# A change to a kernel

A Trainium2 kernel in raw Bass. Each change is traced through the code before it is run; then its result is given, and at the end why.

## The inputs

From the reference program:

~~~python
kernel_name = 'mk_lm_tower_d1_tok_ids2048_r4_e46c6d'
~~~

The reference program's inputs, by name, type and shape:

~~~text
x: int32 [16, 256]
L0_tok_emb_table: float32 [128, 512]
L0_tok_norm_weight: float32 [512]
L0_tok_proj_weight: float32 [512, 512]
L0_attn_Wq: float32 [512, 512]
L0_attn_Wk: float32 [512, 512]
L0_attn_Wv: float32 [512, 512]
L0_attn_Wo: float32 [512, 512]
L0_attn_gamma: float32 [32]
L0_attn_beta: float32 [32]
L0_ffn_SU_ug: float32 [512]
L0_ffn_SU_dp: float32 [2048]
L0_ffn_Wscale_ug: float32 [4096]
L0_ffn_Wscale_dp: float32 [512]
L0_ffn_W_up: float32 [2048, 512]
L0_ffn_W_gate: float32 [2048, 512]
L0_ffn_W_down: float32 [512, 2048]
~~~

## The kernel

This version passes the check below. Parts that the changes do not touch are left out, as marked.

~~~python
from contextlib import ExitStack
import concourse.bass as bass
from concourse import mybir
ALU = mybir.AluOpType
ACT = mybir.ActivationFunctionType
AX = mybir.AxisListType
F32 = mybir.dt.float32
F16 = mybir.dt.float16
I32 = mybir.dt.int32
# ... lines 10 to 34 stand in the diff
    BATCH, SEQ = x.shape
    DH = gamma.shape[0]
    H = D // DH
    INTER = w_up.shape[0]
    DC = D // P
    FT = INTER // P
    T = 512
    NB = BATCH * SEQ // T
    QUADS = H // 4
    GROUPS = 2 * INTER // 512
    GU_UNITS = GROUPS * DC
# ... lines 46 to 54 left out
    with ctx:
# ... lines 56 to 59 left out
        h_table = nc.dram_tensor("h_table", [VOCAB, D], F32, kind="Internal").ap()
        wgu = sb("wgu", [P, 2, GROUPS, DC, 512], F16)
        wd = sb("wd", [P, 2, FT, D], F16)
        att = sb("att", [P, 2, H, P], F16)
        val = sb("val", [P, 2, H, DH + 1], F16)
        wo_t = sb("wo_t", [P, 2, DC, D], F16)
# ... lines 66 to 71 left out
        xT = sb("xT", [P, 2, DC, T], F16)
        h1 = sb("h1", [P, 2, 4, D])
        oT = sb("oT", [P, 2, QUADS, T], F16)
        prod = sb("prod", [P, 2, T])
        p16 = sb("p16", [P, 2, 4, T], F16)
# ... lines 77 to 85 left out
        a32 = sb("a32", [P, T])
# ... lines 87 to 95 left out
        su_u = sb("su_u", [P, DC])
# ... lines 97 to 101 left out
        vn = sb("vn", [P, 16])
# ... lines 103 to 110 left out
        v_diag, gu_diag, d_diag = [x.rearrange("p (a b) -> p a b", a=4) for x in
                                   (late[:, 1024:1536], a32[:, :], prod[:, 0, :])]
        gu_diags = [gu_diag, v_diag]
        ss, rn, rnp, inv = [late[:, 1792 + 32 * i:1824 + 32 * i] for i in range(4)]
        ebound, einv, su_e, ssd, st4, red = [late[:, 1920 + 16 * i:1936 + 16 * i] for i in range(6)]
# ... lines 116 to 124 stand in the diff
        qk = d32[:, 5120:6144]
        qk2 = d32[:, 6144:7168]
# ... lines 127 to 139 stand in the diff
        PICK = banks[4:6]
        COUNT = banks[7]
# ... lines 142 to 148 stand in the diff
        feat_ready score_ready a_sq a_hi a_lo v_hi v_lo wo_hi wo_lo wo_scale
        wv_sq wv_ss wv_diag wo_sq pow_asked pow_given qk_turned qk_copied
        gu_ss gu_rn gu_pow gu_diag mixA_dve mixA_pool mixB_dve mixB_pool
        su_ready turned turned_copied hada_ready w_hi w_lo
# ... lines 153 to 158 left out
        S = {n: sem(n) for n in names}
# ... lines 160 to 162 left out
        def _(sp):
            nc.sync.dma_start(emb_s, emb).then_inc(S["e_land"], 16)
# ... lines 165 to 173 stand in the diff
                src = (w_gate if g < GROUPS // 2 else w_up)[512 * (g % (GROUPS // 2)):512 * (g % (GROUPS // 2)) + 512, :]
                nc.sync.dma_start(raw[g % 3].rearrange("p (a b) -> p a b", a=4),
                                  src.rearrange("(c p) d -> p c d", p=P)).then_inc(S[f"gu_land{g % 3}"], 16)
            def down_load(dt):
                if dt == 0:
                    sp.wait_ge(S["score_ready"], 1)
                    sp.wait_ge(S["feat_ready"], 1)
                    sp.wait_ge(S["v_lo"], 2)
                    sp.wait_ge(S["h_stored"], 16)
# ... lines 183 to 185 left out
                nc.sync.dma_start(down_path[dt][0], w_down[dt * P:(dt + 1) * P, :]).then_inc(S[f"d_land{dt}"], 16)
            for g in range(3):
# ... lines 188 to 202 stand in the diff
                nc.sync.dma_start(ids_b[:, :], x_rows[bass.ds(n, 1), :].broadcast_to([P, T])).then_inc(S["ids_land"], 16)
            def load_ids_columns(n):
                sp.wait_ge(S["c_land"], 16)
# ... lines 206 to 208 left out
            def block_io(b, n):
                for m in range(4):
# ... lines 211 to 214 left out
                    sp.wait_ge(S["c_land"], 16)
# ... lines 216 to 230 left out
        def _(pool):
# ... lines 232 to 241 left out
            def gu_mix(g, st):
                src, dst = (raw[g % 3], mixed) if st == 0 else (mixed, raw[g % 3])
                v, t = [x.rearrange("p (q a b) -> p q a b", a=2, b=P << st) for x in (src, dst)]
                if st == 0:
                    pool.wait_ge(S["gu_land%d" % (g % 3)], 16 * (g // 3 + 1))
                    if g:
                        pool.wait_ge(S["mixB_dve"], g)
                        pool.wait_ge(S["mixB_pool"], g)
                else:
                    pool.wait_ge(S["gu_rn"], g + 1)
                    pool.wait_ge(S["mixA_dve"], g + 1)
                    pool.wait_ge(S["mixA_pool"], g + 1)
                nc.gpsimd.tensor_tensor(part(t[:, :, 1, :]), part(v[:, :, 0, :]), part(v[:, :, 1, :]), ALU.subtract)\
                    .then_inc(S["mixA_pool" if st == 0 else "mixB_pool"], 1)
                if st == 1:
                    power(rn[:, 4 * g:4 * g + 4], ss[:, 4 * g:4 * g + 4]).then_inc(S["gu_pow"], 1)
            pool.wait_ge(S["pow_asked"], 1)
            power(stat[:, 1:2], stat[:, 0:1]).then_inc(S["pow_given"], 1)
            pool.wait_ge(S["wv_ss"], 1)
            power(vn[:, 4:8], vn[:, 0:4]).then_inc(S["wv_diag"], 1)
            pool.wait_ge(S["pow_asked"], 2)
            power(stat[:, 3:4], stat[:, 2:3]).then_inc(S["pow_given"], 1)
            pool.wait_ge(S["pow_asked"], 3)
            power(stat[:, 5:6], stat[:, 4:5]).then_inc(S["pow_given"], 1)
            pool.wait_ge(S["wo_scale"], 1)
            link(nc.gpsimd.partition_all_reduce(red[:, 0:1], st4[:, 4:5], P, bass.bass_isa.ReduceOp.add))
            nc.gpsimd.partition_all_reduce(red[:, 1:2], st4[:, 5:6], P, bass.bass_isa.ReduceOp.max)\
# ... lines 269 to 279 stand in the diff
                    pool.wait_ge(S[f"d_land{dt}"], 16)
                if st == 1:
# ... lines 282 to 287 left out
                if (dt, st) == (3, 3):
                    pool.wait_ge(S["mixB_dve"], GROUPS)
                    pool.wait_ge(S["mixB_pool"], GROUPS)
# ... lines 291 to 293 left out
            def down_scale(step):
                if step == 0:
                    pool.wait_ge(S["e_ready"], 1)
                    link(nc.gpsimd.partition_all_reduce(red[:, 4:5], st4[:, 8:9], P, bass.bass_isa.ReduceOp.add))
                    nc.gpsimd.partition_all_reduce(red[:, 5:6], st4[:, 9:10], P, bass.bass_isa.ReduceOp.max)\
                        .then_inc(S["e_reduced"], 1)
                else:
# ... lines 301 to 314 stand in the diff
                    nc.gpsimd.tensor_tensor(p16[:, 1, h % 4, :], prod[:, h % 2, :], p16[:, 0, h % 4, :], ALU.subtract)\
                        .then_inc(S["pl_done"], 1)
            def attend(n, s):
                if s in SUMS_AT:
                    q = SUMS_AT.index(s)
                    pool.wait_ge(S["oh_done"], QUADS * n + q + 1)
                    nc.gpsimd.tensor_tensor(o16[:, 1, :], wide[:, :], o16[:, 0, :], ALU.subtract)\
                        .then_inc(S["ol_done"], 1)
                if s in ROWS_AT:
                    m = ROWS_AT.index(s)
                    pool.wait_ge(S["h_stored"], 16)
                    pool.wait_ge(S["o_flipped"], QUADS * n + QUADS)
# ... lines 327 to 357 left out
        def _(dve):
# ... lines 359 to 369 left out
            def gu_mix(g, st):
                src, dst = (raw[g % 3], mixed) if st == 0 else (mixed, raw[g % 3])
                v, t = [x.rearrange("p (q a b) -> p q a b", a=2, b=P << st) for x in (src, dst)]
                if st == 0:
                    dve.wait_ge(S["gu_land%d" % (g % 3)], 16 * (g // 3 + 1))
                    if g:
                        dve.wait_ge(S["mixB_dve"], g)
                        dve.wait_ge(S["mixB_pool"], g)
                    butterfly(t, v, S["mixA_dve"])
                else:
                    c = slice(4 * g, 4 * g + 4)
                    dve.wait_ge(S["gu_ss"], 4 * g + 4)
                    nc.vector.tensor_scalar(ss[:, c], ss[:, c], TINY, None, ALU.max).then_inc(S["gu_rn"], 1)
                    dve.wait_ge(S["mixA_dve"], g + 1)
                    dve.wait_ge(S["mixA_pool"], g + 1)
                    butterfly(t, v, S["mixB_dve"])
            def gu_scale(g):
                c = slice(4 * g, 4 * g + 4)
                dve.wait_ge(S["gu_pow"], g + 1)
                link(power_of_two(rnp[:, c], rn[:, c]))
                nc.vector.reciprocal(inv[:, c], rnp[:, c])
                if g > 1:
                    dve.wait_ge(S["turned"], 4 * (g - 1))
                elif g == 1:
                    dve.wait_ge(S["t_ready"], 16)
# ... lines 395 to 400 stand in the diff
            nc.vector.scalar_tensor_tensor(embn, emb_s, stat[:, 1:2], nw_b, ALU.mult, ALU.mult).then_inc(S["emb_n"], 1)
            dve.wait_ge(S["wv_sq"], 4)
            nc.vector.tensor_scalar(vn[:, 0:4], vn[:, 12:16], TINY, None, ALU.max).then_inc(S["wv_ss"], 1)
            dve.wait_ge(S["wv_diag"], 1)
            link(power_of_two(vn[:, 4:8], vn[:, 4:8]))
            link(nc.vector.reciprocal(vn[:, 8:12], vn[:, 4:8]))
            dve.wait_ge(S["c_land"], 16)
            for rt in range(DC):
                last = nc.vector.tensor_scalar(v_diag[:, rt, :], ident, vn[:, 4 + rt:5 + rt], None, ALU.mult)
            last.then_inc(S["wv_diag"], 1)
# ... lines 411 to 417 stand in the diff
            nc.vector.tensor_scalar(stat[:, 4:5], mv[:, 1:2], 1e-5, None, ALU.add).then_inc(S["pow_asked"], 1)
            dve.wait_ge(S["pow_given"], 3)
            nc.vector.tensor_scalar(x1, h_tok, mv[:, 0:1], stat[:, 5:6], ALU.subtract, ALU.mult).then_inc(S["x1_ready"], 1)
            dve.wait_ge(S["wo_sq"], 4)
            nc.vector.reduce_sum(st4[:, 4:5], st4[:, 0:4], AX.X)
            nc.vector.reduce_max(st4[:, 5:6], vn[:, 8:12], AX.X).then_inc(S["wo_scale"], 1)
            dve.wait_ge(S["wo_scale"], 2)
            link(nc.vector.tensor_tensor(red[:, 2:3], red[:, 1:2], red[:, 1:2], ALU.mult))
            nc.vector.scalar_tensor_tensor(red[:, 2:3], red[:, 0:1], TINY, red[:, 2:3], ALU.max, ALU.mult).then_inc(S["wo_scale"], 1)
            dve.wait_ge(S["wo_scale"], 4)
            link(power_of_two(gl[:, 2:3], red[:, 3:4]))
            link(nc.vector.tensor_scalar(vn[:, 0:4], vn[:, 8:12], gl[:, 2:3], 2.0 ** 15, ALU.mult, ALU.mult))
            link(nc.vector.reciprocal(gl[:, 4:5], gl[:, 2:3]))
# ... lines 431 to 438 stand in the diff
            def heads(v, n=2 * H):
# ... lines 440 to 476 stand in the diff
                link(nc.vector.tensor_scalar(ebound.bitcast(U32), ebound.bitcast(U32), 0x7FFFFFFF, None, ALU.bitwise_and))
                link(nc.vector.scalar_tensor_tensor(ebound, inv[:, 0:FT], float(D), ebound, ALU.mult, ALU.mult))
                link(nc.vector.tensor_tensor(ebound, inv[:, FT:2 * FT], ebound, ALU.mult))
# ... lines 480 to 500 left out
            def down_scale(step):
                if step == 0:
                    dve.wait_ge(S["d_ss"], 4 * DC)
                    link(nc.vector.reduce_sum(st4[:, 12:16], ssd.rearrange("p (a b) -> p a b", b=4), AX.X))
                    for _ in range(2):
                        link(nc.vector.tensor_tensor(st4[:, 12:16], st4[:, 12:16], ws_d[:, :], ALU.mult))
                    nc.vector.reduce_sum(st4[:, 8:9], st4[:, 12:16], AX.X)
                    nc.vector.reduce_max(st4[:, 9:10], einv, AX.X).then_inc(S["e_ready"], 1)
                    dve.wait_ge(S["pl_done"], H)
                    for i in range(4):
                        last = nc.vector.tensor_scalar(d_diag[:, i, :], ident, ws_d[:, i:i + 1], None, ALU.mult)
                    last.then_inc(S["d_diag"], 1)
                elif step == 1:
                    dve.wait_ge(S["e_reduced"], 1)
                    link(nc.vector.tensor_tensor(red[:, 6:7], red[:, 5:6], red[:, 5:6], ALU.mult))
                    nc.vector.scalar_tensor_tensor(red[:, 6:7], red[:, 4:5], TINY, red[:, 6:7], ALU.max, ALU.mult)\
                        .then_inc(S["e_ready"], 1)
                else:
                    dve.wait_ge(S["e_reduced"], 2)
                    link(power_of_two(gl[:, 3:4], red[:, 7:8]))
                    link(nc.vector.tensor_scalar(einv, einv, gl[:, 3:4], 2.0 ** 9, ALU.mult, ALU.mult))
                    link(nc.vector.tensor_tensor(su_e, einv, su_d[:, :], ALU.mult))
# ... lines 523 to 550 stand in the diff
                nc.vector.tensor_scalar(onehotT[:, :], ids_b[:, :], iota_col, None, ALU.is_equal)\
# ... lines 552 to 557 left out
                for c in range(4):
                    last = nc.vector.tensor_scalar(onehot[:, c, :], iota_row, ids_f[:, c:c + 1], None, ALU.is_equal)
                last.then_inc(S["onehot_ready"], 1)
# ... lines 561 to 570 left out
            def attend(n, s):
                if s in SUMS_AT:
                    i = QUADS * n + SUMS_AT.index(s)
                    dve.wait_ge(S["heads_ready"], i + 1)
                    for k in range(2):
                        z = HEADS[k][:, :, DH:DH + 1].rearrange("p (m h) a -> p m (h a)", m=2)
                        last = nc.vector.tensor_tensor(zr[:, 2 * k:2 * k + 2, :], z,
# ... lines 578 to 585 left out
                    for k in range(2):
                        last = nc.vector.tensor_tensor(
# ... lines 588 to 612 left out
            def feed(b, s):
                if s < FT:
# ... lines 615 to 619 left out
                    nc.vector.scalar_tensor_tensor(a32[:, :], UP[s % 2][:, :], kap[:, s:s + 1], sg[:, :],
                                                   ALU.mult, ALU.mult).then_inc(S["a_done"], 1)
            def finish(b, m):
# ... lines 623 to 626 left out
                nc.vector.scalar_tensor_tensor(o_out[m][:, :], Y[m][:, :], k_d,
# ... lines 628 to 633 stand in the diff
                unit(us[0])
# ... lines 635 to 656 left out
        def _(act):
# ... lines 658 to 666 left out
            def square_sum(dst, src, name):
                if squares:
                    act.wait_ge(S[squares["last"]], squares[squares["last"]])
                squares[name] = squares.get(name, 0) + 1
                squares["last"] = name
                nc.scalar.activation(sg[:, :], src, ACT.Square, accum_out=dst).then_inc(S[name], 1)
            def copy(dst, src, **kw):
                return nc.scalar.activation(dst, src, ACT.Copy, **kw)
            def gu_squares(g):
                act.wait_ge(S["gu_land%d" % (g % 3)], 16 * (g // 3 + 1))
                for i in range(4):
                    square_sum(ss[:, 4 * g + i:4 * g + i + 1], raw[g % 3][:, 512 * i:512 * i + 512], "gu_ss")
            def down_squares(dt):
                act.wait_ge(S[f"d_land{dt}"], 16)
# ... lines 681 to 728 stand in the diff
                    act.wait_ge(S["hada_ready"], u - 1)
                copy(wt[:, u % 2, :], TURN[u % 2][:, :]).then_inc(S["turned_copied"], 1)
            def unit(u):
                if u + 1 < UNITS:
# ... lines 733 to 741 stand in the diff
                    f = u - GU_UNITS
# ... lines 743 to 748 stand in the diff
                    act.wait_ge(S["p_done"], H * n)
                    copy(cnt[:, :], COUNT[:, :]).then_inc(S["count_copied"], 1)
                if s < H:
                    i = H * n + s
                    act.wait_ge(S["p_done"], i + 1)
                    if s % 4 == 0:
                        act.wait_ge(S["heads_ready"], QUADS * n + s // 4)
                    copy(p16[:, 0, s % 4, :], prod[:, s % 2, :]).then_inc(S["ph_done"], 1)
            def attend(n, s):
                if s in SUMS_AT:
                    q = SUMS_AT.index(s)
                    act.wait_ge(S["o_done"], QUADS * n + q + 1)
# ... lines 761 to 775 left out
                if s in WO_AT:
# ... lines 777 to 779 left out
                    copy(x16[:, 0, :], wide[:, :]).then_inc(S["xh_done"], 1)
            def feed(b, s):
                if s < FT:
                    i = FT * b + s
                    act.wait_ge(S["gate_ready"], i + 1)
# ... lines 785 to 791 stand in the diff
                if s == WO_AT[0]:
                    act.wait_ge(S["d_ss"], 4 * DC)
                    act.wait_ge(S["gu_ss"], 4 * GROUPS)
                product(0, s)
# ... lines 796 to 803 stand in the diff
                for s in range(SLOTS):
# ... lines 805 to 815 left out
        def _(pe):
            mm = nc.tensor.matmul
            def turn(bank, pieces, rights, done):
                for i in range(4):
                    if rights is None:
                        last = nc.tensor.transpose(bank[:, i * P:(i + 1) * P], pieces(i), ident)
                    else:
                        last = mm(bank[:, i * P:(i + 1) * P], pieces(i), rights(i), start=True, stop=True)
                last.then_inc(done, 1)
            def split_mm(dst, w, v, first, final):
# ... lines 826 to 883 stand in the diff
                        pe.wait_ge(S["gu_diag"], g + 1)
                        pe.wait_ge(S["mixB_dve"], g + 1)
                        pe.wait_ge(S["mixB_pool"], g + 1)
                    turn(TURN[u % 2], lambda i: raw[g % 3][:, 512 * i + k * P:512 * i + (k + 1) * P],
                         lambda i: gu_diags[g % 2][:, i, :], S["turned"])
                else:
                    f = u - GU_UNITS
                    if f == 0:
                        pe.wait_ge(S["d_diag"], 1)
                        pe.wait_ge(S["d_mix_dve"], 16)
                        pe.wait_ge(S["d_mix_pool"], 16)
                    turn(TURN[u % 2], lambda i: down_path[i][-1][:, f * P:(f + 1) * P],
                         lambda i: d_diag[:, i, :], S["turned"])
            def unit(u):
                if u + 1 < UNITS:
                    turn_unit(u + 1)
# ... lines 900 to 908 stand in the diff
                    pe.wait_ge(S["h1_done"], 4 * n)
                    if isinstance(n, int) and n == 0:
                        pe.wait_ge(S["qk_copied"], 2)
                        pe.wait_ge(S["a_sq"], 4)
                    for i in range(2):
                        c = SEQ * i
                        mm(COUNT[:, c:c + SEQ], onehot[:, 2 * i, :], cum0, start=True, stop=False)
                        last = mm(COUNT[:, c + P:c + SEQ], onehot[:, 2 * i + 1, :], cum1, start=False, stop=True)
                    last.then_inc(S["count_ready"], 1)
# ... lines 918 to 928 left out
                if s in SUMS_AT:
# ... lines 930 to 934 left out
                    for m in range(4):
                        for j in range(4):
                            for w, p in ((0, 0), (1, 0), (0, 1)):
                                first = m % 2 == 0 and j == 0 and w == 0 and p == 0
                                final = m % 2 == 1 and j == 3 and p == 1
                                last = mm(HEADS[m // 2][:, 4 * (m % 2) + j, :], p16[:, p, j, m * P:(m + 1) * P],
# ... lines 941 to 962 left out
                if s in WO_AT:
# ... lines 964 to 970 left out
                    for k in range(DC):
                        last = split_mm(WOUT[m % 2][:, :], [oT[:, i, k, c] for i in range(2)],
                                        [wo_t[:, i, k, :] for i in range(2)], k == 0, k == DC - 1)
                    last.then_inc(S["wo_ready"], 1)
            def feed(b, s):
                if s < FT:
# ... lines 977 to 984 left out
                    for half, bank, done in ((0, GATE[s % 2], S["gate_ready"]), (1, UP[s % 2], S["up_ready"])):
                        f = half * FT + s
                        c = slice(P * (f % 4), P * (f % 4) + P)
                        for k in range(DC):
                            last = split_mm(bank[:, :], [wgu[:, l, f // 4, k, c] for l in range(2)],
                                            [xT[:, l, k, :] for l in range(2)], k == 0, k == DC - 1)
                        last.then_inc(done, 1)
                else:
# ... lines 993 to 999 left out
                    c = slice(m * P, m * P + P)
                    for f in range(4 * part, 4 * part + 4):
                        last = split_mm(Y[m][:, :], [hid[:, l, f, c] for l in range(2)],
# ... lines 1003 to 1009 stand in the diff
                attend(0, s)
                for u in us[1:]:
                    unit(u)
# ... lines 1013 to 1035 left out
def kernel(**inputs):
# ... lines 1037 to 1044 left out
    for name, a in given.items():
        arrays[f"in_{name}"] = a
        args.append(nc.dram_tensor(f"in_{name}", a.shape, mybir.dt.from_np(a.dtype), kind="ExternalInput").ap())
# ... lines 1048 to 1051 left out
~~~

## The check

Each version is built for the chip and then run in the instruction-level simulator with its race detector on. The run must end, and the outputs must be finite and agree with the reference within bounds. A version can fail by a data race, a semaphore race, a deadlock, NaN or inf, wrong values, a read of memory that it has not written, or a refusal by the build. The simulator fills memory that was never written with NaN and refuses most reads of bytes that still belong to an earlier tile.

## Change 1, to the kernel above

~~~diff
--- before.py
+++ after.py
@@ -10,25 +10,26 @@
 U32 = mybir.dt.uint32
 P = 128
 SLOTS = 32
-UNIT_SLOTS = 24
+EARLY = 12
 W_TOP = 2.0 ** 9
 V_TOP = 2.0 ** 10
 A_TOP = 2.0 ** 10
 TINY = 1e-30
 EXPONENT = 0x7F800000
 def units_of_slot(s):
-    if s < UNIT_SLOTS:
-        g = s // 3
-        return [[4 * g, 4 * g + 1], [4 * g + 2], [4 * g + 3]][s % 3]
-    return [32 + 2 * (s - UNIT_SLOTS), 33 + 2 * (s - UNIT_SLOTS)]
+    if s < 20:
+        return [EARLY + s]
+    t = s - 20
+    return [32 + 4 * (t // 3) + t % 3] + ([35 + 4 * (t // 3)] if t % 3 == 2 else [])
 SUMS_AT = (4, 8, 12, 15)
 O_FLIP_AT = (5, 9, 13, 17)
 ROWS_AT = (17, 20, 23, 26)
 WO_AT = (18, 21, 24, 27)
 X_FLIP_AT = (21, 24, 27, 30)
-DOWN_MIX_AT = ((3, 0, 0), (4, 0, 1), (5, 0, 2), (6, 0, 3), (7, 1, 0), (8, 1, 1), (9, 1, 2), (10, 2, 0), (11, 2, 1),
-               (12, 3, 0), (13, 3, 1), (18, 1, 3), (19, 3, 2), (20, 3, 3), (21, 2, 2), (22, 2, 3))
-DOWN_SQUARES_AT = (3, 6, 9, 12)
+DOWN_MIX_AT = ((1, 0, 0), (2, 0, 1), (3, 0, 2), (4, 0, 3), (5, 1, 0), (6, 1, 1), (7, 1, 2), (8, 2, 0), (9, 2, 1),
+               (10, 3, 0), (11, 3, 1), (12, 1, 3), (14, 3, 2), (15, 3, 3), (16, 2, 2), (17, 2, 3))
+DOWN_SQUARES_AT = (1, 5, 7, 9)
+DOWN_SCALE_AT = (15, 16, 17, 18)
 def tower(nc, x, emb, norm_w, proj_w, wq, wk, wv, wo, gamma, beta, su_ug, su_dp, wsc_ug, wsc_dp,
           w_up, w_gate, w_down, c_square, c_half, c_column, out):
     VOCAB, D = emb.shape
@@ -116,9 +117,12 @@
         ident, hada = late[:, 1536:1664], late[:, 1664:1792]
         g32 = wgu[:, :, :, :, :].rearrange("p a b c d -> p (a b c d)").bitcast(F32)
         d32 = wd[:, :, :, :].rearrange("p a b c -> p (a b c)").bitcast(F32)
-        small_raw = [g32[:, 2048 * i:2048 * (i + 1)].rearrange("p (a b) -> p a b", a=4) for i in range(5)]
-        small_t = [g32[:, 10240 + 2048 * i:12288 + 2048 * i].rearrange("p (a b) -> p a b", a=4) for i in range(3)]
-        small_t.append(d32[:, 0:2048].rearrange("p (a b) -> p a b", a=4))
+        spare = xT[:, :, :, :].rearrange("p a b c -> p (a b c)").bitcast(F32)
+        small_raw, small_t = [[v.rearrange("p (a b) -> p a b", a=4) for v in vs] for vs in (
+            [spare, p16[:, :, :, :].rearrange("p a b c -> p (a b c)").bitcast(F32), g32[:, 4096:6144], g32[:, 6144:8192],
+             h1[:, 0, :, :].rearrange("p a b -> p (a b)")],
+            [oT[:, :, :, :].rearrange("p a b c -> p (a b c)").bitcast(F32), g32[:, 12288:14336], g32[:, 14336:16384],
+             d32[:, 0:2048]])]
         emb_s, embn, nw_b = d32[:, 2048:2560], d32[:, 2560:3072], d32[:, 3072:3584]
         h_tok, x1 = d32[:, 3584:4096], d32[:, 4096:4608]
         xTf = d32[:, 4608:5120]
@@ -127,13 +131,12 @@
         gb = d32[:, 7168:7232]
         stat = d32[:, 7232:7360]
         quarter = [d32[:, 2048 * i:2048 * i + 2048] for i in range(4)]
-        spare = xT[:, :, :, :].rearrange("p a b c -> p (a b c)").bitcast(F32)
         down_path = [[quarter[0], quarter[1], quarter[0], quarter[1], quarter[3]],
                      [quarter[2], quarter[1], quarter[2], quarter[1], raw[2]],
                      [quarter[0], spare, quarter[0], quarter[1], raw[0]],
                      [quarter[2], spare, quarter[2], quarter[1], mixed]]
         qkT = d32[:, 2048:3072]
-        sq = small_raw[0]
+        sq = small_raw[2]
         banks = [ctx.enter_context(nc.psum_tensor(f"bank{i}", [P, 512], F32)) for i in range(8)]
         GATE, UP = banks[0:2], banks[2:4]
         Y = banks[0:4]
@@ -142,7 +145,8 @@
         HEADS = [banks[6 + i][:, 0:8 * (DH + 1)].rearrange("p (i d) -> p i d", d=DH + 1) for i in range(2)]
         WOUT = banks[6:8]
         TURN, HADA = banks[0:2], banks[2:4]
-        names = """c_land e_land p_land w_land gb_land gu_land0 gu_land1 gu_land2 par_land h_stored
+        TURN_SMALL, VT, PROJ, QKV, SCORE = banks[4:6], banks[6], banks[7], [banks[7], banks[6], banks[5]], banks[4:8]
+        names = """c_land e_land p_land w_land0 w_land1 w_land2 w_land3 gu_land0 gu_land1 gu_land2 par_land h_stored
         ids_land idc_land hrow_land stored
         dve_step pool_step act_step
         emb_ss emb_n t_ready t_copied vt_ready vt_copied proj_ready tok_ready x1_ready qkv_ready
@@ -165,9 +169,8 @@
             nc.sync.dma_start(nw_b, rows(norm_w, D)).then_inc(S["e_land"], 16)
             nc.sync.dma_start(late[:, 1536:1792], c_square).then_inc(S["c_land"], 16)
             nc.sync.dma_start(small_raw[0], proj_w.rearrange("(c p) d -> p c d", p=P)).then_inc(S["p_land"], 16)
-            for i, w in enumerate((wq, wk, wv)):
-                nc.sync.dma_start(small_raw[1 + i], w.rearrange("(c p) d -> p c d", p=P)).then_inc(S["w_land"], 16)
-            nc.sync.dma_start(small_raw[4], wo.rearrange("(c p) d -> p c d", p=P)).then_inc(S["w_land"], 16)
+            for i, w in ((2, wv), (0, wq), (1, wk), (3, wo)):
+                nc.sync.dma_start(small_raw[1 + i], w.rearrange("(c p) d -> p c d", p=P)).then_inc(S[f"w_land{i}"], 16)
             def gu_load(g):
                 if g >= 3:
                     sp.wait_ge(S["turned"], 4 * (g - 2))
@@ -188,15 +191,15 @@
                 gu_load(g)
             nc.sync.dma_start(ids_b[:, :], x_rows[0:1, :].broadcast_to([P, T])).then_inc(S["ids_land"], 16)
             nc.sync.dma_start(ids_c[:, :], x_cols[0, :, :]).then_inc(S["idc_land"], 16)
+            gu_load(3)
+            gu_load(4)
             down_load(0)
             down_load(1)
-            gu_load(3)
-            gu_load(4)
+            gu_load(5)
+            gu_load(6)
             down_load(2)
-            gu_load(5)
+            gu_load(7)
             down_load(3)
-            gu_load(6)
-            gu_load(7)
             def load_ids_rows(n):
                 sp.wait_ge(S["c_land"], 16)
                 sp.wait_ge(S["onehotT_ready"], n)
@@ -269,11 +272,13 @@
                 .then_inc(S["wo_scale"], 1)
             pool.wait_ge(S["wo_scale"], 3)
             power(red[:, 3:4], red[:, 2:3]).then_inc(S["wo_scale"], 1)
-            gu_mix(0, 0)
-            gu_mix(0, 1)
+            for g in range(3):
+                gu_mix(g, 0)
+                gu_mix(g, 1)
             pool.wait_ge(S["pow_asked"], 4)
             power(stat[:, 96:128], stat[:, 64:96]).then_inc(S["pow_given"], 1)
-            gu_mix(1, 0)
+            gu_mix(3, 0)
+            gu_mix(3, 1)
             def down_mix(k):
                 _, dt, st = DOWN_MIX_AT[k]
                 if st == 0:
@@ -301,14 +306,14 @@
                     pool.wait_ge(S["e_ready"], 2)
                     power(red[:, 7:8], red[:, 6:7]).then_inc(S["e_reduced"], 1)
             def prepare(s):
-                g, step = (s + 1) // 3 + 1, (s + 1) % 3
+                g, step = s // 4 + 4, s % 4
                 if g < GROUPS and step < 2:
                     gu_mix(g, step)
                 for k in range(len(DOWN_MIX_AT)):
                     if DOWN_MIX_AT[k][0] == s:
                         down_mix(k)
-                if s in (21, 22):
-                    down_scale(s - 21)
+                if s in DOWN_SCALE_AT[1:3]:
+                    down_scale(s - DOWN_SCALE_AT[1])
             def product(n, h):
                 if h < H:
                     pool.wait_ge(S["ph_done"], H * n + h + 1)
@@ -395,6 +400,15 @@
                 for i in range(4):
                     last = nc.vector.tensor_scalar(gu_diags[g % 2][:, i, :], ident, rnp[:, 4 * g + i:4 * g + i + 1], None, ALU.mult)
                 last.then_inc(S["gu_diag"], 1)
+            def unit(u):
+                dve.wait_ge(S["w_hi"], u + 1)
+                if u < GU_UNITS:
+                    nc.vector.scalar_tensor_tensor(wgu[:, 1, u // 4, u % 4, :], HADA[u % 2][:, :], su_u[:, u % 4:u % 4 + 1],
+                                                   wgu[:, 0, u // 4, u % 4, :], ALU.mult, ALU.subtract).then_inc(S["w_lo"], 1)
+                else:
+                    f = u - GU_UNITS
+                    nc.vector.scalar_tensor_tensor(wd[:, 1, f, :], HADA[u % 2][:, :], su_e[:, f:f + 1],
+                                                   wd[:, 0, f, :], ALU.mult, ALU.subtract).then_inc(S["w_lo"], 1)
             dve.wait_ge(S["emb_ss"], 1)
             nc.vector.tensor_scalar(stat[:, 0:1], stat[:, 10:11], 1.0 / D, 1e-6, ALU.mult, ALU.add).then_inc(S["pow_asked"], 1)
             dve.wait_ge(S["pow_given"], 1)
@@ -411,7 +425,7 @@
             dve.wait_ge(S["emb_ss"], 2)
             nc.vector.tensor_scalar(stat[:, 2:3], stat[:, 11:12], 1.0 / D, 1e-6, ALU.mult, ALU.add).then_inc(S["pow_asked"], 1)
             dve.wait_ge(S["pow_given"], 2)
-            nc.vector.tensor_scalar(h_tok, banks[7][:, :], stat[:, 3:4], None, ALU.mult).then_inc(S["tok_ready"], 1)
+            nc.vector.tensor_scalar(h_tok, PROJ[:, :], stat[:, 3:4], None, ALU.mult).then_inc(S["tok_ready"], 1)
             dve.wait_ge(S["tok_ready"], 1)
             link(nc.vector.bn_stats(bn[:, :], h_tok))
             link(nc.vector.bn_aggr(mv[:, :], bn[:, :]))
@@ -431,8 +445,11 @@
             nc.vector.tensor_scalar(k_o, gl[:, 4:5], 2.0 ** -15 / V_TOP, None, ALU.mult).then_inc(S["wo_scale"], 1)
             nc.vector.memset(val[:, 0, :, DH:DH + 1], 1.0)
             nc.vector.memset(val[:, 1, :, DH:DH + 1], 0.0).then_inc(S["v_lo"], 1)
-            gu_mix(0, 0)
-            gu_mix(0, 1)
+            for g in range(3):
+                gu_mix(g, 0)
+                gu_mix(g, 1)
+                if g < 2:
+                    gu_scale(g)
             dve.wait_ge(S["par_land"], PARAMS)
             nc.vector.tensor_scalar(su_u[:, :], su_u[:, :], W_TOP, None, ALU.mult).then_inc(S["su_ready"], 1)
             dve.wait_ge(S["qkv_ready"], 1)
@@ -440,37 +457,53 @@
                 return v.rearrange("p (h d) -> p h d", d=DH)
             def wide_row(v, n):
                 return v.rearrange("p (a d) -> p a d", a=1).broadcast_to([P, n, DH])
+            dve.wait_ge(S["v_hi"], 1)
+            nc.vector.scalar_tensor_tensor(val[:, 1, :, 0:DH], heads(QKV[2][:, :]), V_TOP, val[:, 0, :, 0:DH],
+                                           ALU.mult, ALU.subtract).then_inc(S["v_lo"], 1)
             for i in range(2):
-                last = nc.vector.tensor_tensor(heads(qk[:, 512 * i:512 * i + 512]), heads(banks[2 + i][:, :]),
+                last = nc.vector.tensor_tensor(heads(qk[:, 512 * i:512 * i + 512]), heads(QKV[i][:, :]),
                                                wide_row(gb[:, 0:32], H), ALU.mult)
             link(last)
+            unit(0)
             link(nc.vector.tensor_tensor(heads(qk2), heads(qk), wide_row(gb[:, 32:64], 2 * H), ALU.add))
+            unit(1)
             link(nc.vector.reduce_sum(stat[:, 32:64], heads(qk2), AX.X))
             link(nc.vector.tensor_scalar(stat[:, 32:64], stat[:, 32:64], 1.0 / DH, None, ALU.mult))
             def per_head(v):
                 return v.rearrange("p (h a) -> p h a", a=1).broadcast_to([P, 2 * H, DH])
             link(nc.vector.tensor_tensor(heads(qk), heads(qk2), per_head(stat[:, 32:64]), ALU.subtract))
+            unit(2)
             link(nc.vector.tensor_tensor(qk2, qk, qk, ALU.mult))
             link(nc.vector.reduce_sum(stat[:, 64:96], heads(qk2), AX.X))
             nc.vector.tensor_scalar(stat[:, 64:96], stat[:, 64:96], 1.0 / DH, 1e-5, ALU.mult, ALU.add)\
                 .then_inc(S["pow_asked"], 1)
-            dve.wait_ge(S["v_hi"], 1)
-            nc.vector.scalar_tensor_tensor(val[:, 1, :, 0:DH], heads(banks[4][:, :]), V_TOP, val[:, 0, :, 0:DH],
-                                           ALU.mult, ALU.subtract)\
-                .then_inc(S["v_lo"], 1)
+            unit(3)
+            def wo_low(k):
+                dve.wait_ge(S["wo_hi"], k + 1)
+                nc.vector.scalar_tensor_tensor(wo_t[:, 1, k, :], TURN_SMALL[k % 2][:, :], vn[:, k:k + 1], wo_t[:, 0, k, :],
+                                               ALU.mult, ALU.subtract).then_inc(S["wo_lo"], 1)
+            wo_low(0)
+            wo_low(1)
+            gu_scale(2)
+            unit(4)
+            wo_low(2)
+            wo_low(3)
+            unit(5)
             dve.wait_ge(S["pow_given"], 4)
             nc.vector.tensor_tensor(heads(qk2), heads(qk), per_head(stat[:, 96:128]), ALU.mult).then_inc(S["feat_ready"], 1)
-            gu_scale(0)
-            gu_mix(1, 0)
-            for k in range(DC):
-                dve.wait_ge(S["wo_hi"], k + 1)
-                nc.vector.scalar_tensor_tensor(wo_t[:, 1, k, :], TURN[k % 2][:, :], vn[:, k:k + 1], wo_t[:, 0, k, :],
-                                               ALU.mult, ALU.subtract).then_inc(S["wo_lo"], 1)
+            unit(6)
+            gu_mix(3, 0)
+            unit(7)
+            gu_mix(3, 1)
+            unit(8)
+            unit(9)
+            gu_scale(3)
             att_v = att[:, :, :, :].rearrange("p l (q j) v -> p l j q v", j=4)
             for j in range(4):
                 dve.wait_ge(S["a_hi"], j + 1)
                 nc.vector.scalar_tensor_tensor(att_v[:, 1, j, :, :], sq[:, j, :].rearrange("p (q v) -> p q v", v=P), 32.0,
                                                att_v[:, 0, j, :, :], ALU.mult, ALU.subtract).then_inc(S["a_lo"], 1)
+            unit(10)
             def down_bound():
                 link(nc.vector.scalar_tensor_tensor(sc[:, :], inv, 1.0 / (W_TOP * D ** 0.5), ws_g[:, :], ALU.mult, ALU.mult))
                 link(nc.vector.tensor_tensor(ebound, ws_g[:, 0:FT], ws_g[:, FT:2 * FT], ALU.mult))
@@ -523,28 +556,19 @@
                     link(nc.vector.reciprocal(gl[:, 5:6], gl[:, 3:4]))
                     nc.vector.tensor_scalar(k_d, gl[:, 5:6], 2.0 ** -24 / INTER ** 0.5, None, ALU.mult).then_inc(S["e_ready"], 1)
             def prepare(s):
-                g, step = (s + 1) // 3 + 1, (s + 1) % 3
+                g, step = s // 4 + 4, s % 4
                 if g < GROUPS:
                     if step < 2:
                         gu_mix(g, step)
-                    else:
+                    elif step == 2:
                         gu_scale(g)
                 for k in range(len(DOWN_MIX_AT)):
                     if DOWN_MIX_AT[k][0] == s:
                         down_mix(k)
-                if s == 20:
+                if s == DOWN_SCALE_AT[0]:
                     down_bound()
-                if s in (21, 22, 23):
-                    down_scale(s - 21)
-            def unit(u):
-                dve.wait_ge(S["w_hi"], u + 1)
-                if u < GU_UNITS:
-                    nc.vector.scalar_tensor_tensor(wgu[:, 1, u // 4, u % 4, :], HADA[u % 2][:, :], su_u[:, u % 4:u % 4 + 1],
-                                                   wgu[:, 0, u // 4, u % 4, :], ALU.mult, ALU.subtract).then_inc(S["w_lo"], 1)
-                else:
-                    f = u - GU_UNITS
-                    nc.vector.scalar_tensor_tensor(wd[:, 1, f, :], HADA[u % 2][:, :], su_e[:, f:f + 1],
-                                                   wd[:, 0, f, :], ALU.mult, ALU.subtract).then_inc(S["w_lo"], 1)
+                if s in DOWN_SCALE_AT[1:]:
+                    down_scale(s - DOWN_SCALE_AT[1])
             def ids(n):
                 dve.wait_ge(S["ids_land"], 16 * (n + 1))
                 dve.wait_ge(S["picked"], H * n)
@@ -628,6 +652,7 @@
                                                h1[:, bass.ds(b % 2, 1), m, :].rearrange("p a d -> p (a d)"),
                                                ALU.mult, ALU.add).then_inc(S["y_done" if m < 3 else "y_last_done"], 1)
             ids(0)
+            unit(11)
             for s in range(SLOTS):
                 product(0, s)
                 us = units_of_slot(s)
@@ -681,48 +706,6 @@
                 for i in range(4):
                     src = down_path[dt][0]
                     square_sum(ssd[:, 4 * dt + i:4 * dt + i + 1], src[:, 512 * i:512 * i + 512], "d_ss")
-            act.wait_ge(S["e_land"], 32)
-            square_sum(stat[:, 10:11], emb_s, "emb_ss")
-            act.wait_ge(S["vt_ready"], 1)
-            copy(xTf, banks[6][:, :]).then_inc(S["vt_copied"], 1)
-            def small_copy(u):
-                act.wait_ge(S["t_ready"], u + 1)
-                copy(small_t[u // 4][:, u % 4, :], TURN[u % 2][:, :]).then_inc(S["t_copied"], 1)
-            for u in range(4):
-                small_copy(u)
-            act.wait_ge(S["w_land"], 64)
-            for rt in range(DC):
-                square_sum(vn[:, 12 + rt:13 + rt], small_raw[3][:, rt, :], "wv_sq")
-            act.wait_ge(S["proj_ready"], 1)
-            square_sum(stat[:, 11:12], banks[7][:, :], "emb_ss")
-            for rt in range(DC):
-                square_sum(st4[:, rt:rt + 1], small_raw[4][:, rt, :], "wo_sq")
-            for u in range(4, 10):
-                small_copy(u)
-            act.wait_ge(S["tok_ready"], 1)
-            nc.scalar.dma_start(h_table, h_tok).then_inc(S["h_stored"], 16)
-            for u in range(10, 16):
-                small_copy(u)
-            act.wait_ge(S["vt_ready"], 2)
-            copy(xTf, banks[6][:, :]).then_inc(S["vt_copied"], 1)
-            gu_squares(0)
-            gu_squares(1)
-            act.wait_ge(S["qkv_ready"], 1)
-            copy(val[:, 0, :, 0:DH], banks[4][:, :].rearrange("p (h d) -> p h d", d=DH), scale=V_TOP).then_inc(S["v_hi"], 1)
-            act.wait_ge(S["wo_scale"], 5)
-            for k in range(DC):
-                act.wait_ge(S["t_ready"], 17 + k)
-                copy(wo_t[:, 0, k, :], TURN[k % 2][:, :], scale=vn[:, k:k + 1]).then_inc(S["wo_hi"], 1)
-            for i in range(2):
-                act.wait_ge(S["qk_turned"], i + 1)
-                copy(qkT[:, 512 * i:512 * i + 512], banks[6 + i][:, :]).then_inc(S["qk_copied"], 1)
-            act.wait_ge(S["score_ready"], 1)
-            att_v = att[:, :, :, :].rearrange("p l (q j) v -> p l j q v", j=4)
-            for j in range(4):
-                nc.scalar.activation(sq[:, j, :], banks[2 + j][:, :], ACT.Square).then_inc(S["a_sq"], 1)
-            for j in range(4):
-                act.wait_ge(S["a_sq"], j + 1)
-                copy(att_v[:, 0, j, :, :], sq[:, j, :].rearrange("p (q v) -> p q v", v=P), scale=32.0).then_inc(S["a_hi"], 1)
             def turn_copy(u):
                 act.wait_ge(S["turned"], u + 1)
                 if u >= 2:
@@ -733,9 +716,10 @@
                     turn_copy(u + 1)
                 act.wait_ge(S["hada_ready"], u + 1)
                 if u == 0:
+                    act.wait_ge(S["su_ready"], 1)
+                if u == 16:
                     act.wait_ge(S["a_lo"], 4)
                     act.wait_ge(S["h_stored"], 16)
-                    act.wait_ge(S["su_ready"], 1)
                 if u < GU_UNITS:
                     copy(wgu[:, 0, u // 4, u % 4, :], HADA[u % 2][:, :], scale=su_u[:, u % 4:u % 4 + 1]).then_inc(S["w_hi"], 1)
                 else:
@@ -743,6 +727,66 @@
                     if f == 0:
                         act.wait_ge(S["e_ready"], 3)
                     copy(wd[:, 0, f, :], HADA[u % 2][:, :], scale=su_e[:, f:f + 1]).then_inc(S["w_hi"], 1)
+            act.wait_ge(S["e_land"], 32)
+            square_sum(stat[:, 10:11], emb_s, "emb_ss")
+            act.wait_ge(S["vt_ready"], 1)
+            copy(xTf, VT[:, :]).then_inc(S["vt_copied"], 1)
+            def small_copy(u):
+                act.wait_ge(S["t_ready"], u + 1)
+                copy(small_t[u // 4][:, u % 4, :], TURN_SMALL[u % 2][:, :]).then_inc(S["t_copied"], 1)
+            for u in range(4):
+                small_copy(u)
+            act.wait_ge(S["w_land2"], 16)
+            for rt in range(DC):
+                square_sum(vn[:, 12 + rt:13 + rt], small_raw[3][:, rt, :], "wv_sq")
+            act.wait_ge(S["proj_ready"], 1)
+            square_sum(stat[:, 11:12], PROJ[:, :], "emb_ss")
+            for u in range(4, 10):
+                small_copy(u)
+            act.wait_ge(S["tok_ready"], 1)
+            nc.scalar.dma_start(h_table, h_tok).then_inc(S["h_stored"], 16)
+            act.wait_ge(S["w_land3"], 16)
+            for rt in range(DC):
+                square_sum(st4[:, rt:rt + 1], small_raw[4][:, rt, :], "wo_sq")
+            for u in range(10, 16):
+                small_copy(u)
+            act.wait_ge(S["vt_ready"], 2)
+            copy(xTf, VT[:, :]).then_inc(S["vt_copied"], 1)
+            for g in range(3):
+                gu_squares(g)
+            act.wait_ge(S["qkv_ready"], 1)
+            copy(val[:, 0, :, 0:DH], QKV[2][:, :].rearrange("p (h d) -> p h d", d=DH), scale=V_TOP).then_inc(S["v_hi"], 1)
+            turn_copy(0)
+            unit(0)
+            unit(1)
+            def wo_high(k):
+                if k == 0:
+                    act.wait_ge(S["wo_scale"], 5)
+                act.wait_ge(S["t_ready"], 17 + k)
+                copy(wo_t[:, 0, k, :], TURN_SMALL[k % 2][:, :], scale=vn[:, k:k + 1]).then_inc(S["wo_hi"], 1)
+            wo_high(0)
+            wo_high(1)
+            unit(2)
+            unit(3)
+            wo_high(2)
+            wo_high(3)
+            for u in range(4, 8):
+                unit(u)
+            for i in range(2):
+                act.wait_ge(S["qk_turned"], i + 1)
+                copy(qkT[:, 512 * i:512 * i + 512], banks[6 + i][:, :]).then_inc(S["qk_copied"], 1)
+            gu_squares(3)
+            unit(8)
+            act.wait_ge(S["score_ready"], 1)
+            att_v = att[:, :, :, :].rearrange("p l (q j) v -> p l j q v", j=4)
+            for j in range(4):
+                nc.scalar.activation(sq[:, j, :], SCORE[j][:, :], ACT.Square).then_inc(S["a_sq"], 1)
+            unit(9)
+            for j in range(4):
+                act.wait_ge(S["a_sq"], j + 1)
+                copy(att_v[:, 0, j, :, :], sq[:, j, :].rearrange("p (q v) -> p q v", v=P), scale=32.0).then_inc(S["a_hi"], 1)
+            unit(10)
+            unit(11)
             def product(n, s):
                 if s == 0:
                     act.wait_ge(S["count_ready"], n + 1)
@@ -785,7 +829,6 @@
                     nc.scalar.activation(sg[:, :], GATE[s % 2][:, :], ACT.Silu, scale=sc[:, s:s + 1]).then_inc(S["silu_done"], 1)
                     act.wait_ge(S["a_done"], i + 1)
                     copy(hid[:, 0, s, :], a32[:, :]).then_inc(S["ah_done"], 1)
-            turn_copy(0)
             for s in range(SLOTS):
                 us = units_of_slot(s)
                 unit(us[0])
@@ -796,8 +839,8 @@
                 attend(0, s)
                 for u in us[1:]:
                     unit(u)
-                if s % 3 == 2 and (s + 1) // 3 + 1 < GROUPS:
-                    gu_squares((s + 1) // 3 + 1)
+                if s % 4 == 0 and s // 4 + 4 < GROUPS:
+                    gu_squares(s // 4 + 4)
                 if s in DOWN_SQUARES_AT:
                     down_squares(DOWN_SQUARES_AT.index(s))
             with act.Fori(0, NB - 1) as b:
@@ -826,58 +869,9 @@
                 mm(dst, w[0], v[0], start=first, stop=False)
                 mm(dst, w[0], v[1], start=False, stop=False)
                 return mm(dst, w[1], v[0], start=False, stop=final)
-            pe.wait_ge(S["c_land"], 16)
-            pe.wait_ge(S["emb_n"], 1)
-            turn(banks[6], lambda i: embn[:, i * P:(i + 1) * P], None, S["vt_ready"])
-            def small_unit(u):
-                if u >= 2 and u < 18:
-                    pe.wait_ge(S["t_copied"], u - 1)
-                if u >= 18:
-                    pe.wait_ge(S["wo_lo"], u - 17)
-                w = small_raw[u // 4]
-                k = u % 4
-                r = (lambda i: v_diag[:, i, :]) if u // 4 == 3 else None
-                turn(TURN[u % 2], lambda i: w[:, i, k * P:(k + 1) * P], r, S["t_ready"])
-            pe.wait_ge(S["p_land"], 16)
-            for u in range(4):
-                small_unit(u)
-            pe.wait_ge(S["vt_copied"], 1)
-            pe.wait_ge(S["t_copied"], 4)
-            for k in range(DC):
-                last = mm(banks[7][:, :], xTf[:, k * P:(k + 1) * P], small_t[0][:, k, :], start=(k == 0), stop=(k == DC - 1))
-            last.then_inc(S["proj_ready"], 1)
-            pe.wait_ge(S["w_land"], 64)
-            for u in range(4, 16):
-                if u == 12:
-                    pe.wait_ge(S["wv_diag"], 2)
-                small_unit(u)
-            pe.wait_ge(S["x1_ready"], 1)
-            turn(banks[6], lambda i: x1[:, i * P:(i + 1) * P], None, S["vt_ready"])
-            pe.wait_ge(S["vt_copied"], 2)
-            pe.wait_ge(S["t_copied"], 16)
-            for i in range(3):
-                for k in range(DC):
-                    last = mm(banks[2 + i][:, :], xTf[:, k * P:(k + 1) * P], small_t[1 + i][:, k, :],
-                              start=(k == 0), stop=(k == DC - 1))
-            last.then_inc(S["qkv_ready"], 1)
-            for u in range(16, 20):
-                small_unit(u)
-            pe.wait_ge(S["feat_ready"], 1)
-            for i in range(2):
-                turn(banks[6 + i], lambda j: qk2[:, 512 * i + j * P:512 * i + (j + 1) * P], None, S["qk_turned"])
-            pe.wait_ge(S["qk_copied"], 2)
-            pe.wait_ge(S["v_lo"], 2)
-            for q in range(QUADS):
-                for j in range(4):
-                    r = slice(DH * j, DH * j + DH)
-                    last = mm(banks[2 + j][:, q * P:(q + 1) * P], qkT[r, q * P:(q + 1) * P],
-                              qkT[r, 512 + q * P:512 + (q + 1) * P], start=True, stop=True)
-            last.then_inc(S["score_ready"], 1)
             def turn_unit(u):
                 if u >= 2:
                     pe.wait_ge(S["turned_copied"], u - 1)
-                else:
-                    pe.wait_ge(S["wo_lo"], 3 + u)
                 if u < GU_UNITS:
                     g, k = u // 4, u % 4
                     if k == 0:
@@ -900,9 +894,69 @@
                 pe.wait_ge(S["turned_copied"], u + 1)
                 if u >= 2:
                     pe.wait_ge(S["w_lo"], u - 1)
-                else:
-                    pe.wait_ge(S["a_sq"], 4)
                 mm(HADA[u % 2][:, :], hada, wt[:, u % 2, :], start=True, stop=True).then_inc(S["hada_ready"], 1)
+            pe.wait_ge(S["c_land"], 16)
+            pe.wait_ge(S["emb_n"], 1)
+            turn(VT, lambda i: embn[:, i * P:(i + 1) * P], None, S["vt_ready"])
+            def small_unit(u):
+                if u >= 2 and u < 18:
+                    pe.wait_ge(S["t_copied"], u - 1)
+                if u >= 18:
+                    pe.wait_ge(S["wo_lo"], u - 17)
+                w = small_raw[u // 4]
+                k = u % 4
+                r = (lambda i: v_diag[:, i, :]) if u // 4 == 3 else None
+                turn(TURN_SMALL[u % 2], lambda i: w[:, i, k * P:(k + 1) * P], r, S["t_ready"])
+            pe.wait_ge(S["p_land"], 16)
+            for u in range(4):
+                small_unit(u)
+            pe.wait_ge(S["vt_copied"], 1)
+            pe.wait_ge(S["t_copied"], 4)
+            for k in range(DC):
+                last = mm(PROJ[:, :], xTf[:, k * P:(k + 1) * P], small_t[0][:, k, :], start=(k == 0), stop=(k == DC - 1))
+            last.then_inc(S["proj_ready"], 1)
+            for u in range(4, 16):
+                if u in (4, 8):
+                    pe.wait_ge(S[f"w_land{u // 4 - 1}"], 16)
+                if u == 12:
+                    pe.wait_ge(S["wv_diag"], 2)
+                small_unit(u)
+            pe.wait_ge(S["x1_ready"], 1)
+            turn(VT, lambda i: x1[:, i * P:(i + 1) * P], None, S["vt_ready"])
+            pe.wait_ge(S["vt_copied"], 2)
+            pe.wait_ge(S["t_copied"], 16)
+            for i in range(3):
+                for k in range(DC):
+                    last = mm(QKV[i][:, :], xTf[:, k * P:(k + 1) * P], small_t[1 + i][:, k, :],
+                              start=(k == 0), stop=(k == DC - 1))
+            last.then_inc(S["qkv_ready"], 1)
+            turn_unit(0)
+            unit(0)
+            unit(1)
+            pe.wait_ge(S["v_lo"], 2)
+            small_unit(16)
+            small_unit(17)
+            unit(2)
+            unit(3)
+            small_unit(18)
+            small_unit(19)
+            for u in range(4, 8):
+                unit(u)
+            pe.wait_ge(S["feat_ready"], 1)
+            for i in range(2):
+                turn(banks[6 + i], lambda j: qk2[:, 512 * i + j * P:512 * i + (j + 1) * P], None, S["qk_turned"])
+            unit(8)
+            pe.wait_ge(S["qk_copied"], 2)
+            pe.wait_ge(S["wo_lo"], 4)
+            for q in range(QUADS):
+                for j in range(4):
+                    r = slice(DH * j, DH * j + DH)
+                    last = mm(SCORE[j][:, q * P:(q + 1) * P], qkT[r, q * P:(q + 1) * P],
+                              qkT[r, 512 + q * P:512 + (q + 1) * P], start=True, stop=True)
+            last.then_inc(S["score_ready"], 1)
+            unit(9)
+            unit(10)
+            unit(11)
             def attend(n, s):
                 if s == 0:
                     pe.wait_ge(S["onehot_ready"], 2 * n + 2)
@@ -1003,7 +1057,6 @@
                                         [wd[:, l, f, :] for l in range(2)], f == 0, f == FT - 1)
                     if part == 3:
                         last.then_inc(S["y_ready"], 1)
-            turn_unit(0)
             for s in range(SLOTS):
                 us = units_of_slot(s)
                 unit(us[0])
~~~

### Trace

1. The hunks in order.
- Slot tables: 12 units go early; the mix, squares and scale slots move.
- Aliases: `small_raw` and `small_t` now lie over `xT`, `p16`, `h1[:,0]`, `oT` and parts of `wgu`/`wd`; `sq = small_raw[2]`.
- Banks: small turns on 4, 5; VT 6; PROJ 7; QKV 7, 6, 5; SCORE 4 to 7.
- `w_land` splits into four semaphores.
- SP reorders `gu_load` and `down_load`.
- Pool and DVE run groups 0 to 3 early; DVE interleaves `unit`, `wo_low` and `gu_scale`.
- ACT and PE are interleaved likewise. The waits on `wo_lo` (turn 0, 1) and `a_sq` (hada 0, 1) go, and `a_lo`/`h_stored` move to u == 16.

2. Coverage of units. Slots 0 to 19 give units 12 to 31. Slot 20 gives 32, slot 22 gives 34 and 35, slot 31 (t = 11) gives 46 and 47. With 0 to 11 early, all 48 occur once, in order, on PE, ACT and DVE. DVE puts `unit(11)` after `ids(0)`; the order still holds.

3. Shapes. `xT`, `p16` and `oT` each hold 2*4*512 F16, which is 2048 F32; `h1[:,0]` holds 4*512 F32. Each matches the (4, 512) view. No allocation grows.

4. Do the early weights overwrite small data? Unit u writes `wgu[:,0]` at F32 offset 256u and `wgu[:,1]` at 8192+256u. Units 0 to 15 cover 0:4096 and 8192:12288. The small pieces sit at 4096:8192 and 12288:16384. Unit 16 reaches 4096, where `sq` lies, and ACT there does `act.wait_ge(S["a_lo"], 4)`. DVE's write at 12288 follows `w_hi` 17, after the QKV matmuls read `small_t[1]`. Both overlaps are ordered.

5. The other aliases. `p16` holds wq until turns 4 to 7; its first new write is ACT's `product`, far after `t_copied` 16. `oT` is read by PROJ and rewritten from slot 5. `xT` is read by turns 0 to 3 and rewritten as `spare` in slot 8, after `d_land2`, which follows `score_ready`. `h1[:,0]` is read by ACT squares and turns 16 to 19. The lines that first fill h1 are left out, but the row slots start at 17, long after `wo_lo` 4.

6. Landing waits. PE waits `w_land0` at u = 4 and `w_land1` at u = 8. At u = 12, `wv_diag` 2 descends from ACT's wait on `w_land2`. Does PE read wo at turn 16 unlanded? PE waited `t_copied` 16, and ACT issues copies 10 to 15 after `act.wait_ge(S["w_land3"], 16)`. So wo has landed.

7. Banks. QKV[0] (7) and QKV[1] (6) follow `x1_ready` and `vt_copied` 2; QKV[2] (5) follows `t_copied` 16. Turn 17 writes bank 5, read by ACT and DVE as V: `pe.wait_ge(S["v_lo"], 2)` stands before it. The q/k turns on 6 and 7 follow `feat_ready`, which is after DVE read both. SCORE on 4 and 5 needs the wo turns consumed: `pe.wait_ge(S["wo_lo"], 4)`; on 6 and 7, `qk_copied` 2. COUNT on bank 7 keeps `a_sq` 4. Banks 0 to 3 have no earlier user, so the removed waits on turn 0, 1 and hada 0, 1 protect nothing. The collision that the Trainium skill's PSUM page describes, two engines on one bank and quadrant, is kept apart by these waits.

8. Attention table. The picks read `att`. PE waits `onehot_ready` 2, which DVE raises in `ids(0)` after its four `a_lo` writes, themselves after `a_hi`. That order is unchanged.

9. Does the prologue deadlock?
- DVE `gu_scale(0)` needs `gu_pow` 1 from Pool, which has passed `wo_scale` 3. `gu_scale(1)` needs `t_ready` 16, which PE reaches without DVE's later work. `gu_mix(2, 1)` needs `gu_ss` 12, and ACT squares three groups before `qkv_ready`.
- DVE `unit(0)` needs `w_hi` 1; ACT needs `su_ready`, raised before.
- DVE `unit(3)` needs ACT `unit(3)`, reached after `wo_high(1)`; turns 16 and 17 need only `v_lo` 2. PE hada 3 needs `w_lo` 2.
- PE turn 18 needs `wo_lo` 1, which DVE does after `unit(3)`. ACT copies 18 and 19 then pass, and DVE `unit(4)` gets `w_hi` 5.
- PE turn 8, inside `unit(7)`, needs `gu_diag` 3: `gu_scale(2)` comes before DVE `unit(4)` and needs `gu_pow` 3 and `turned` 4.
- `feat_ready` comes after `unit(5)`; PE needs it after `unit(7)`, whose hada wants `w_lo` 6, given by `unit(5)`.
- DVE `gu_mix(3, 1)` needs `gu_ss` 16. ACT squares group 3 after `qk_copied`, which needs only `feat_ready`; `gu_load(3)` needs `turned` 4. PE turn 12, in `unit(11)`, needs `gu_diag` 4, raised by `gu_scale(3)` after `unit(9)`. The chain ends.

10. SP in order: `gu_load(4)` needs `turned` 8 (PE `unit(6)`); down 0 needs `score_ready`, `feat_ready`, `v_lo`, `h_stored`; `gu_load(5)` needs 12 (`unit(10)`); `gu_load(6)` needs 16 (slot 2). Down 2 reuses quarter 0, last read by mix (0,2) in slot 3, and is wanted by squares in slot 7. `gu_load(7)` needs 20 (slot 6) and is wanted in slot 12. Down 3 reuses quarter 2 after slot 7 and is wanted in slot 9. The exact waits of down 2 and 3 are left out, but the mix sequence is the old one shifted, so counts on it keep their meaning.

11. Middle groups. g = 4: mix in slots 0 and 1, squares at the end of slot 0, scale in slot 2, turn 16 in slot 3. g = 7: slots 12, 13, 14, turn 28 in slot 15. Diagonals alternate, and `turned >= 4 * (g - 1)` frees the pair member used by g-2. Mix (1,3) writes `raw[2]` in slot 12, whose last group, 5, is fully turned in slot 10. Mix (2,3) writes `raw[0]` in slot 17, with group 6 turned in slot 14. Mix (3,3) writes `mixed` in slot 15 behind the wait on `mixB` 8.

12. Down scale. `down_bound` in slot 15 reads all of `inv`, complete in slot 14. Step 0 in slot 16 writes `d_diag` over `prod[:,0]` behind `pl_done` 16, which Pool reaches in slot 15. Pool serves slots 16 and 17, DVE 17 and 18, and ACT wants `e_ready` 3 in slot 20. Turn 32, in `unit(31)` of slot 19, wants the 16 mixes, done in slot 17. Unit 32+f writes quarter 3 from f = 8 at columns 256(f-8); turn f has by then read columns below 128(f+1), which covers 256(f-7) for f up to 15.

13. Forecast: no fault was found. The riskiest new access is the early wgu writing next to `sq` and the small weights; the offsets of step 4 and `act.wait_ge(S["a_lo"], 4)` at u == 16 close it. The remaining risk lies in omitted waits and aliases of other tiles. The version is expected to pass.

Verdict before the run: it passes the check (chance of passing: 82 in 100).

### Result

The version passed the check.

## Why change 1 passed

A near version failed with a data race:

~~~text
RaceCondition: Single-core race (core 0)
WRITE(a32) without proper synchronization with prior op READ(a32) which is PE instruction #227, but this WRITE is only synchronized with PE instructions through #224.
Prior Instruction I-2953 :  PE Matmult wait:S[turned_copied]>=16 out=[dt.float32@bank1_set:[[512, 128], [1, 128]]] in=[dt.float32@a32_set:[[512, 128], [1, 128]], dt.float32@hid_set+2176:[[8192, 128], [1, 128]]] start_tensor_calc=True stop_tensor_calc=True tile_size=(128, 128) tile_position=(0, 0) 
[cut]
~~~

From that version to this one:

~~~diff
--- before.py
+++ after.py
@@ -561,5 +561,5 @@
                     if step < 2:
                         gu_mix(g, step)
-                    else:
+                    elif step == 2:
                         gu_scale(g)
                 for k in range(len(DOWN_MIX_AT)):
~~~

The easiest place to break is the group schedule, now four slots long: `g, step = s // 4 + 4, s % 4`. The mixes use steps 0 and 1, the scale uses step 2, and step 3 must do nothing on DVE. The line `elif step == 2:` ensures that. In slots 2, 6, 10 and 14, `gu_scale` runs once each for groups 4 to 7.

The near version has `else:` there, so step 3 calls `gu_scale(g)` again. In slot 3 the repeat for group 4 rewrites `gu_diags[0]`, which is `a32`. Of its waits, `gu_pow` 5 concerns Pool and `turned` 12 covers only the turns of groups 0 to 2, so neither orders it after all the group 4 turns.

The message fits: I-2953 writes bank1, reads `a32` and waits `turned_copied` >= 16, which is turn 17 (`pe.wait_ge(S["turned_copied"], u - 1)`, `TURN[1]`). The message does not name the writing instruction; the repeated diagonal write of slot 3 is the likely one.

With one call per group, `turned >= 4 * (g - 1)` is enough: all readers of the same diagonal buffer, those of group g-2, have finished. The old three-slot schedule was safe with `else:`, because step 2 was its only remaining step. The rule comes from the code and the message.

On a chip. No chip run of this version is shown, and a pass in the simulator leaves that open.

The trace in hindsight. The forecast was right. Step 11 decided it: it places the scale of group 4 in slot 2 and that of group 7 in slot 14, and finds that `turned >= 4 * (g - 1)` frees the buffer used by g-2. It never tests step 3, where a second call would break that argument, nor quotes `elif step == 2:`. Step 13 names the `wgu` aliases as the riskiest access, a real risk that step 4 closes, but not the near version's.

Steps 5 and 10 rest partly on left-out lines: the first fill of h1, and the waits of down loads 2 and 3. The pass settles both for the simulator only.

To carry over. When a software pipeline's period grows from three slots to four, run every residue through each branch, and check that a bare `else` does not repeat a buffer write whose wait covers only one call per group.
